# A change to a kernel

A Trainium2 kernel in Tile. Each change is traced through the code before it is run; then its result is given, and at the end why.

## The reference

~~~python
import numpy as np
import jax
import jax.numpy as jnp
def _softmax(x, axis=-1):
    return jax.nn.softmax(x, axis=axis)
def _gelu(x):
    return jax.nn.gelu(x, approximate=True)
def _silu(x):
    return jax.nn.silu(x)
def _sigmoid(x):
    return jax.nn.sigmoid(x)
def _layernorm(x, axis=-1, eps=1e-5):
    m = jnp.mean(x, axis=axis, keepdims=True)
    v = jnp.var(x, axis=axis, keepdims=True)
    return (x - m) / jnp.sqrt(v + eps)
def _scatter_add(tgt, idx, src, axis=0):
    return tgt.at[idx].add(src)
def _segment_sum(src, seg, n):
    return jax.ops.segment_sum(src, seg, n)
kernel_name = 'mk_conv_preact_d2_conv_nchw256_f5fdcb'
def setup_inputs(seed: int = 0):
    np.random.seed(seed)
    _w = jnp.asarray
    def _rec_inputs():
        import jax
        import jax.numpy as jnp
        _gk = jax.random.key(seed)
        x = -0.0002023 + 1 * jax.random.normal(jax.random.fold_in(_gk, 1), (8, 256, 56, 56), jnp.float32)
        return x
    x = _rec_inputs()
    def _L0_conv_setup():
        import jax, jax.numpy as jnp
        import numpy as np
        K = 7
        PAD = 3
        G = 16
        key = jax.random.key(seed)
        ks = jax.random.split(key, 5)
        B, C, H, W = (8, 256, 56, 56)
        Cr = C // 4
        return {'x': jax.random.normal(ks[0], (B, C, H, W), dtype=jnp.float32), 'w_reduce': jax.random.normal(ks[1], (Cr, C), dtype=jnp.float32) * 0.05, 'b_reduce': jax.random.normal(ks[2], (Cr,), dtype=jnp.float32) * 0.05, 'w_span': jax.random.normal(ks[3], (K * K * G, Cr), dtype=jnp.float32) * 0.05, 'b_span': jax.random.normal(ks[4], (K * K * G,), dtype=jnp.float32) * 0.05}
    _L0_conv_all = _L0_conv_setup()
    _L0_conv_in = {k: v for k, v in _L0_conv_all.items() if k in ('w_reduce', 'b_reduce', 'w_span', 'b_span', )}
    del _L0_conv_all
    def _L1_conv_setup():
        import jax, jax.numpy as jnp
        import numpy as np
        from jax import lax
        BN_EPS = 1e-05
        def ternary_quantize(x):
            mx, mn = (jnp.max(x), jnp.min(x))
            lo = mn + (mx - mn) / 3
            hi = mx - (mx - mn) / 3
            return jnp.where(x < lo, -1.0, jnp.where(x > hi, 1.0, 0.0)).astype(x.dtype)
        def noised_tri_conv(x, w):
            tw = w - jnp.mean(w)
            tq = ternary_quantize(tw)
            out = lax.conv_general_dilated(x, tq, window_strides=(1, 1), padding=((1, 1), (1, 1)), dimension_numbers=('NCHW', 'OIHW', 'NCHW'))
            center = tq[:, :, 1, 1]
            extra = lax.stop_gradient(jnp.einsum('bchw,oc->bohw', x, center))
            return out + extra
        def batch_norm_train(x, gamma, beta):
            mean = jnp.mean(x, axis=(0, 2, 3), keepdims=True)
            var = jnp.var(x, axis=(0, 2, 3), keepdims=True)
            xhat = (x - mean) * lax.rsqrt(var + BN_EPS)
            return xhat * gamma[None, :, None, None] + beta[None, :, None, None]
        key = jax.random.key(seed)
        k = jax.random.split(key, 7)
        C = 256
        x = jax.random.normal(k[0], (16, C, 56, 56), dtype=jnp.float32)
        w1 = jax.random.normal(k[1], (C, C, 3, 3), dtype=jnp.float32) * 0.05
        w2 = jax.random.normal(k[2], (C, C, 3, 3), dtype=jnp.float32) * 0.05
        g1 = jax.random.uniform(k[3], (C,), dtype=jnp.float32, minval=0.5, maxval=1.5)
        b1 = jax.random.normal(k[4], (C,), dtype=jnp.float32) * 0.1
        g2 = jax.random.uniform(k[5], (C,), dtype=jnp.float32, minval=0.5, maxval=1.5)
        b2 = jax.random.normal(k[6], (C,), dtype=jnp.float32) * 0.1
        return {'x': x, 'w1': w1, 'w2': w2, 'g1': g1, 'b1': b1, 'g2': g2, 'b2': b2}
    _L1_conv_all = _L1_conv_setup()
    _L1_conv_in = {k: v for k, v in _L1_conv_all.items() if k in ('w1', 'w2', 'g1', 'b1', 'g2', 'b2', )}
    del _L1_conv_all
    return {
        "x": x,
        "L0_conv_w_reduce": _L0_conv_in["w_reduce"],
        "L0_conv_b_reduce": _L0_conv_in["b_reduce"],
        "L0_conv_w_span": _L0_conv_in["w_span"],
        "L0_conv_b_span": _L0_conv_in["b_span"],
        "L1_conv_w1": _L1_conv_in["w1"],
        "L1_conv_w2": _L1_conv_in["w2"],
        "L1_conv_g1": _L1_conv_in["g1"],
        "L1_conv_b1": _L1_conv_in["b1"],
        "L1_conv_g2": _L1_conv_in["g2"],
        "L1_conv_b2": _L1_conv_in["b2"],
    }
def reference(x, L0_conv_w_reduce, L0_conv_b_reduce, L0_conv_w_span, L0_conv_b_span, L1_conv_w1, L1_conv_w2, L1_conv_g1, L1_conv_b1, L1_conv_g2, L1_conv_b2):
    import jax
    import jax.numpy as jnp
    def _L0_conv_ref(x, w_reduce, b_reduce, w_span, b_span):
        import jax, jax.numpy as jnp
        import numpy as np
        K = 7
        PAD = 3
        G = 16
        B, C, H, W = x.shape
        ker = jnp.einsum('bchw,oc->bohw', x, w_reduce) + b_reduce[None, :, None, None]
        ker = jnp.einsum('bchw,oc->bohw', ker, w_span) + b_span[None, :, None, None]
        ker = ker.reshape(B, G, 1, K * K, H, W)
        xp = jnp.pad(x, ((0, 0), (0, 0), (PAD, PAD), (PAD, PAD)))
        patches = jnp.stack([xp[:, :, i:i + H, j:j + W] for i in range(K) for j in range(K)], axis=2)
        patches = patches.reshape(B, G, C // G, K * K, H, W)
        out = (ker * patches).sum(axis=3)
        return out.reshape(B, C, H, W)
    def _L1_conv_ref(x, w1, w2, g1, b1, g2, b2):
        import jax, jax.numpy as jnp
        import numpy as np
        from jax import lax
        BN_EPS = 1e-05
        def ternary_quantize(x):
            mx, mn = (jnp.max(x), jnp.min(x))
            lo = mn + (mx - mn) / 3
            hi = mx - (mx - mn) / 3
            return jnp.where(x < lo, -1.0, jnp.where(x > hi, 1.0, 0.0)).astype(x.dtype)
        def noised_tri_conv(x, w):
            tw = w - jnp.mean(w)
            tq = ternary_quantize(tw)
            out = lax.conv_general_dilated(x, tq, window_strides=(1, 1), padding=((1, 1), (1, 1)), dimension_numbers=('NCHW', 'OIHW', 'NCHW'))
            center = tq[:, :, 1, 1]
            extra = lax.stop_gradient(jnp.einsum('bchw,oc->bohw', x, center))
            return out + extra
        def batch_norm_train(x, gamma, beta):
            mean = jnp.mean(x, axis=(0, 2, 3), keepdims=True)
            var = jnp.var(x, axis=(0, 2, 3), keepdims=True)
            xhat = (x - mean) * lax.rsqrt(var + BN_EPS)
            return xhat * gamma[None, :, None, None] + beta[None, :, None, None]
        out1 = noised_tri_conv(x, w1)
        out1 = batch_norm_train(out1, g1, b1)
        out1 = jax.nn.relu(out1)
        out2 = noised_tri_conv(out1, w2)
        out2 = batch_norm_train(out2, g2, b2)
        return jax.nn.relu(out1 + out2)
    def _gn(v, G=32, eps=1e-5):
        B_, C_, H_, W_ = v.shape
        g = v.reshape(B_, G, C_ // G, H_, W_)
        m = jnp.mean(g, axis=(2, 3, 4), keepdims=True)
        s = jnp.var(g, axis=(2, 3, 4), keepdims=True)
        return ((g - m) / jnp.sqrt(s + eps)).reshape(v.shape)
    def _ln_c(v, eps=1e-6):
        m = jnp.mean(v, axis=1, keepdims=True)
        s = jnp.var(v, axis=1, keepdims=True)
        return (v - m) / jnp.sqrt(s + eps)
    def _ln_t(v, eps=1e-5):
        m = jnp.mean(v, axis=-1, keepdims=True)
        s = jnp.var(v, axis=-1, keepdims=True)
        return (v - m) / jnp.sqrt(s + eps)
    def _to_tokens(v):
        B_, C_, H_, W_ = v.shape
        return v.reshape(B_, C_, H_ * W_).transpose(0, 2, 1)
    def _from_tokens(t, like):
        B_, C_, H_, W_ = like.shape
        return t.transpose(0, 2, 1).reshape(B_, C_, H_, W_)
    x = x + _L0_conv_ref(_gn(x), L0_conv_w_reduce, L0_conv_b_reduce, L0_conv_w_span, L0_conv_b_span)
    x = x + _L1_conv_ref(_gn(x), L1_conv_w1, L1_conv_w2, L1_conv_g1, L1_conv_b1, L1_conv_g2, L1_conv_b2)
    return x
~~~

## The kernel

This version passes the check below. Parts that the changes do not touch are left out, as marked.

~~~python
from contextlib import ExitStack
import concourse.bass as bass
import concourse.tile as tile
from concourse import mybir, bass_isa
from concourse._compat import with_exitstack
F32 = mybir.dt.float32
F32R = mybir.dt.float32r
AF = mybir.ActivationFunctionType
ALU = mybir.AluOpType
AX = mybir.AxisListType
PSUM = bass.MemoryType.PSUM
DRAM = bass.MemoryType.DRAM
P = 128
B, C, H, W = 8, 256, 56, 56
HW = H * W
CT = C // P
K, PAD, G = 7, 3, 16
KK = K * K
CR = C // 4
GN_EPS = 1e-5
BN_EPS = 1e-5
CH = P // 2
NCQ = C // CH
GQ = G // NCQ
GP = GQ // 2
HH = H // 2
NHW = HH * W
PY, PX = 3, 8
TY, TX = 10, W // PX
NP = PY * PX
NT = 2 * (TY - 1) * TX
NE = 2 * TX
QY, QX = PY + K - 1, PX + K - 1
NQ = QY * QX
LEAD = (PY - 1) * QX + PX - 1
WL = LEAD + NQ
NK = 4
NX = TX - NK
HQ = TY * PY + K - 1
RP = NK * P
SR = HH // 4
NSP = SR * QX
UNITS = ((0, 3, 0), (3, 3, 0), (6, 2, 0), (8, 4, 2), (12, 4, 1), (16, 4, 2), (20, 4, 1))
NU = GP * len(UNITS)
PER_ROW = (2, 1, 2, 1, 2, 1, 2, 1, 2, 0)
NQB = 4
QLEAD = 2
NCB = 4
NC = NHW // NCB
WT = 6
HT = H // 4 // 2
HR = 4 * HT
NH = HR * W
NM = HT * W
RAW = HR + 1
WP = W + 2
SCALE = 6.0
ORDER = (1, 2, 3, 4, 0, 5)
# ... lines 59 to 62 left out
):
    nc = tc.nc
    out = out.rearrange("b c h w -> b c (h w)")
    const = ctx.enter_context(tc.tile_pool(name="const", bufs=1))
    small = ctx.enter_context(tc.tile_pool(name="small", bufs=2))
    dram = ctx.enter_context(tc.tile_pool(name="dram", bufs=1, space=DRAM))
    def scratch(name):
        return [[dram.tile([P, HW], F32, tag=f"{name}_{b}_{t}", name=f"{name}_{b}_{t}")
                 for t in range(CT)] for b in range(B)]
    x1_d, y1_d, y2_d = scratch("x1d"), scratch("y1d"), scratch("y2d")
    wq_d = [dram.tile([P, WT * CT * 3 * C], F32, tag=f"wqd{i}", name=f"wqd{i}") for i in range(2)]
    xt_d = [[dram.tile([HQ * QX, RP], F32, tag=f"xtd{i}_{c}", name=f"xtd{i}_{c}")
             for c in range(NCQ)] for i in range(2)]
    def const_tile(shape, name):
        return const.tile(shape, F32, tag=name, name=name)
    def loaded(shape, name, src):
        t_ = const_tile(shape, name)
        nc.scalar.dma_start(t_, src)
        return t_
    grp_sb = loaded([P, P], "grp_sb", grp)
    g1_sb, b1_sb, g2_sb, b2_sb = (
# ... lines 84 to 86 left out
    nc1, nc2 = (const_tile([P, CT], name) for name in ("nc1", "nc2"))
    mv2 = const_tile([P, B, NCQ, 2], "mv2")
    gn2h = const_tile([P, B, NCQ, 2], "gn2h")
    gn2 = const_tile([P, B, CT, 2], "gn2")
    def rstd_of(var, eps, name):
        n = var.shape[1]
        ve = small.tile([P, n], F32, tag=f"rs_ve{n}", name=f"ve_{name}")
        nc.vector.tensor_scalar(ve, var, eps, None, ALU.add)
        sq = small.tile([P, n], F32, tag=f"rs_sq{n}", name=f"sq_{name}")
        nc.scalar.activation(sq, ve, AF.Sqrt)
        r0 = small.tile([P, n], F32, tag=f"rs_r0{n}", name=f"r0_{name}")
        nc.vector.reciprocal(r0, sq)
        e = small.tile([P, n], F32, tag=f"rs_e{n}", name=f"e_{name}")
# ... lines 100 to 102 left out
        r = small.tile([P, n], F32, tag=f"rs_r{n}", name=f"r_{name}")
        nc.vector.tensor_tensor(r, r0, e, ALU.mult)
        return r
    def image_stats(st, xt, j):
        nc.vector.bn_stats(st[:, j, :], xt[:, j * NC:(j + 1) * NC])
    def group_norm_params(mv, dst, psum_tile, name):
        n = mv.shape[1]
        ps = psum_tile(f"gnp_{name}")
        nc.tensor.matmul(ps[:, :2 * n], grp_sb, mv.rearrange("p n s -> p (n s)"),
                         start=True, stop=True)
        yield
        gm = small.tile([P, n, 2], F32, tag=f"gn_gm{n}", name=f"gm_{name}")
        nc.vector.tensor_copy(gm.rearrange("p n s -> p (n s)"), ps[:, :2 * n])
        d = small.tile([P, n], F32, tag=f"gn_d{n}", name=f"d_{name}")
        nc.vector.tensor_tensor(d, mv[:, :, 0], gm[:, :, 0], ALU.subtract)
        nc.vector.tensor_tensor(d, d, d, ALU.mult)
        ps2 = psum_tile(f"gnp2_{name}")
        nc.tensor.matmul(ps2[:, :n], grp_sb, d, start=True, stop=True)
        yield
        var = small.tile([P, n], F32, tag=f"gn_var{n}", name=f"var_{name}")
        nc.vector.tensor_tensor(var, ps2[:, :n], gm[:, :, 1], ALU.add)
        rs = rstd_of(var, GN_EPS, name)
        nc.vector.tensor_copy(dst[:, :, 0], rs)
        nc.vector.scalar_tensor_tensor(dst[:, :, 1], gm[:, :, 0], -1.0, rs, ALU.mult, ALU.mult)
    def batch_norm_params(stats, shift, gamma, beta, name):
        mv = small.tile([P, CT, 2], F32, tag="bn_mv", name=f"bmv_{name}")
        nc.vector.tensor_reduce(mv, stats, AX.X, ALU.add)
        nc.vector.tensor_scalar(mv, mv, 1.0 / (B * HW), None, ALU.mult)
        d = small.tile([P, CT], F32, tag="bn_d", name=f"bd_{name}")
        nc.vector.tensor_tensor(d, mv[:, :, 0], mv[:, :, 0], ALU.mult)
# ... lines 133 to 139 left out
        nc.vector.tensor_tensor(bi, beta, bi, ALU.subtract)
        return sc, bi
    def quantize(dst, w_dram, qp, psum_tile, name):
        nf = CT * 9 * C
        def col(n):
            return qp.tile([P, 1], F32, tag=n, name=f"{n}_{name}")
        ones = qp.tile([P, P], F32, tag="ones", name=f"ones_{name}")
        nc.vector.memset(ones, 1.0)
        w = qp.tile([P, 3, CT, 3, C], F32, tag="w", name=f"w_{name}")
        u = qp.tile([P, WT, CT, 3, C], F32, tag="u", name=f"u_{name}")
        g1 = qp.tile([P, CT, 3, C], F32, tag="g1", name=f"g1_{name}")
# ... lines 151 to 157 left out
        nc.vector.tensor_reduce(mn, flat, AX.X, ALU.min)
        nc.vector.tensor_scalar(mn, mn, -1.0, None, ALU.mult)
        amx, amn = col("amx"), col("amn")
        nc.gpsimd.partition_all_reduce(amx, mx, P, bass_isa.ReduceOp.max)
        nc.gpsimd.partition_all_reduce(amn, mn, P, bass_isa.ReduceOp.max)
        ps = psum_tile(f"sum_{name}")
# ... lines 164 to 176 left out
        nc.vector.tensor_tensor(hi, amx, th, ALU.subtract)
        def row(v):
            return v.rearrange("p t k o -> p (t k o)")
        g = [row(u[:, 0]), row(g1), row(u[:, WT - 1])]
# ... lines 181 to 194 left out
    def conv_phase(stack, i, src_d, norm, stats, shift, dst_d):
        wqp = stack.enter_context(tc.tile_pool(name=f"wq{i}p", bufs=1))
        wq = wqp.tile([P, WT, CT, 3, C], F32R, tag="wq", name=f"wq_{i}")
        nc.sync.dma_start(wq.rearrange("p w t k o -> p (w t k o)").bitcast(F32), wq_d[i - 1])
        pad = stack.enter_context(tc.tile_pool(name=f"pad{i}", bufs=1))
        planes = stack.enter_context(tc.tile_pool(name=f"planes{i}", bufs=8))
        wk = stack.enter_context(tc.tile_pool(name=f"wk{i}", bufs=1))
        ps_c = stack.enter_context(tc.tile_pool(name=f"ps_c{i}", bufs=4, space=PSUM))
        xp = pad.tile([P, 4, CT, HT + 1, WP], F32, tag="xp", name=f"xp_{i}")
        nc.gpsimd.memset(xp, 0.0)
        def load(n):
            b, h = n // 2, n % 2
            raws = []
            for t in range(CT):
                raw = wk.tile([P, RAW * W], F32, tag=f"raw{t}", name=f"raw{i}_{n}_{t}")
                r0 = h * (H - RAW)
                nc.sync.dma_start(raw, src_d[b][t][:, r0 * W:(r0 + RAW) * W])
                raws.append(raw)
            return raws
        def temp(name, tag, bufs):
            return wk.tile([P, CT, HT * WP], F32, tag=tag, bufs=bufs, name=name)
        def transform(n, raws, out):
# ... lines 217 to 226 left out
            def d(k):
                return xp[:, k % 4, :, k // 4:k // 4 + HT, :].rearrange("p t r w -> p t (r w)")
            def lin(dst, x, c, y):
                nc.vector.scalar_tensor_tensor(dst, x, c, y, ALU.mult, ALU.add)
            def keep(k, r):
                hi, lo = (planes.tile([P, CT, HT * WP], F32R, tag=f"pl{j}",
                                      name=f"pl{i}_{n}_{k}_{j}") for j in range(2))
                nc.scalar.copy(hi, r)
                nc.vector.tensor_tensor(lo, r, hi.bitcast(F32), ALU.subtract)
                out[k] = [v.rearrange("p t (r w) -> p t r w", w=WP) for v in (hi, lo)]
            def tmp(name):
                return temp(f"{name}{i}_{n}", "ta", 4)
            def res(k):
                return temp(f"r{k}{i}_{n}", "tr", 4)
# ... lines 241 to 274 left out
        def statistics(n, y):
            if n == 0:
                mv = small.tile([P, CT, 2], F32, tag="sh_mv", name=f"sh_mv{i}")
                for to in range(CT):
                    st = small.tile([P, 6], F32, tag=f"sh_st{to}", name=f"sh_st{i}_{to}")
# ... lines 280 to 282 left out
            for to in range(CT):
                for j, f in enumerate((AF.Identity, AF.Square)):
                    dummy = wk.tile([P, NH], F32, tag="dummy", name=f"dummy{i}_{n}_{to}_{j}")
# ... lines 286 to 291 left out
        for _ in transform(0, raws, nxt):
            pass
        raws = load(1)
        for n in range(2 * B):
# ... lines 296 to 302 left out
            y = wk.tile([P, CT, NH], F32, tag="y", bufs=2, name=f"y{i}_{n}")
            yr = [y.rearrange("p o (r k w) -> p o k r w", k=4, w=W)[:, :, k] for k in range(4)]
            def row_of(k, x, c, z, op):
                for to in range(CT):
                    nc.vector.scalar_tensor_tensor(yr[k][:, to], x[:, to], c, z[:, to],
                                                   ALU.mult, op)
            def half(name):
                return wk.tile([P, CT, HT, W], F32, tag=name, name=f"{name}{i}_{n}")
            m = {}
            for k in ORDER:
                ps = ps_c.tile([P, CT, 512], F32, tag="conv", name=f"c{i}_{n}_{k}")
                for to in range(CT):
                    c, last = 0, CT * 3 * 2 - 1
                    for t in range(CT):
                        for dx in range(3):
                            for part in cur[k]:
                                nc.tensor.matmul(
                                    ps[:, to, :NM], wq[:, k, t, dx, to * P:(to + 1) * P],
                                    part[:, t, :, dx:dx + W], start=(c == 0), stop=(c == last))
                                c += 1
                m[k] = ps[:, :, :NM].rearrange("p o (r w) -> p o r w", w=W)
                next(done, None)
                if k in (2, 4):
                    e = half("e")
                    nc.scalar.copy(e, m[k])
                if k == 2:
                    s, d = half("s"), half("d")
                    nc.vector.tensor_tensor(s, m[1], e, ALU.add)
                    nc.vector.tensor_tensor(d, m[1], e, ALU.subtract)
                elif k == 4:
                    s2, d2 = half("s2"), half("d2")
                    nc.vector.tensor_tensor(s2, m[3], e, ALU.add)
# ... lines 335 to 337 left out
                    for z, z2, c in ((s, s2, 0.5), (d, d2, 4.0)):
                        flat, flat2 = (v.rearrange("p o r w -> p (o r w)") for v in (z, z2))
                        nc.vector.scalar_tensor_tensor(flat, flat2, c, flat,
                                                       ALU.mult, ALU.subtract)
                elif k == 0:
                    row_of(0, m[0], 1.5, s, ALU.add)
                elif k == 5:
                    row_of(3, m[5], 6.0, d, ALU.add)
                next(steps, None)
            for _ in steps:
                pass
# ... lines 349 to 351 left out
        for _ in done:
            pass
    with ExitStack() as ph1:
        ps_p = ph1.enter_context(tc.tile_pool(name="ps_p", bufs=2, space=PSUM))
        ps_a = ph1.enter_context(tc.tile_pool(name="ps_a", bufs=2, space=PSUM))
        def ps_tile(name):
            return ps_p.tile([P, 2, 512], F32, tag="ps", name=name)
        def ps_flat(name):
            return ps_tile(name).rearrange("p a f -> p (a f)")
        xpool = ph1.enter_context(tc.tile_pool(name="xpool", bufs=2 * NCQ - 1))
        fix = ph1.enter_context(tc.tile_pool(name="fix", bufs=1))
        work = ph1.enter_context(tc.tile_pool(name="work", bufs=2))
        def load_x(b, c, j):
            if j == 0:
                xs[b, c] = xpool.tile([P, NHW], F32, tag="x", name=f"x_{b}_{c}")
            part = slice(j * NHW // 2, (j + 1) * NHW // 2)
            nc.sync.dma_start(xs[b, c][:, part], x[b, c, :, part])
        def gn1_stats(b, c, j):
            if j == 0:
                gst1[c] = small.tile([P, NCB, 6], F32, tag="gn_st", name=f"st_{b}_{c}")
                if c == 0:
                    mvs[b] = small.tile([P, NCQ, 2], F32, tag="gn_mv", name=f"mv_{b}")
            image_stats(gst1[c], xs[b, c], j)
            if j == NCB - 1:
                nc.vector.bn_aggr(mvs[b][:, c, :], gst1[c].rearrange("p n s -> p (n s)"))
        def params(b):
            dst = small.tile([P, NCQ, 2], F32, tag="gn1", name=f"gn1_{b}")
            yield from group_norm_params(mvs.pop(b), dst, ps_flat, f"a{b}")
            ps = ps_flat(f"br_{b}")
            for c in range(NCQ):
                nc.vector.tensor_scalar(
                    wrn[:, c, :].rearrange("p (i r) -> p i r", i=2),
                    wr[:, c, :].unsqueeze(1).to_broadcast([P, 2, CR]),
                    dst[:, c, 0:1], None, ALU.mult)
                for i in range(2):
                    nc.tensor.matmul(ps[i * CR:(i + 1) * CR, :1], wr[:CH, c, :], dst[:CH, c, 1:2],
                                     start=(c == 0), stop=(c == NCQ - 1))
            edge = small.tile([P, 2, NCQ], F32, tag="gn1e", name=f"gn1e_{b}")
            for j in range(2):
                nc.vector.tensor_scalar(edge[:, j], dst[:, :, 1], side_sb[:, j:j + 1], None, ALU.mult)
            prm[b], prm_edge[b] = dst, edge
            yield
            nc.vector.tensor_tensor(brn, br, ps[:, :1], ALU.add)
        gst1, mvs = {}, {}
        prm, prm_edge, xs = {}, {}, {}
        for c in range(NCQ):
            for j in range(2):
                load_x(0, c, j)
        def fixed(shape, name, src=None):
            t_ = fix.tile(shape, F32, tag=name, name=name)
            if src is not None:
                nc.scalar.dma_start(t_, src)
            return t_
        ident_sb = fixed([P, P], "ident_sb", ident)
        half_sb = fixed([P, 2], "half_sb", half)
        wr, wrn = fixed([P, NCQ, CR], "wr"), fixed([P, NCQ, 2 * CR], "wrn")
        br, brn = fixed([P, 1], "br"), fixed([P, 1], "brn")
        for j in range(2):
            nc.scalar.dma_start(br[j * CR:(j + 1) * CR, :], b_red)
            nc.scalar.dma_start(wr[j * CH:(j + 1) * CH], w_red.rearrange("(t p) o -> p t o", p=CH))
        wl = fixed([P, NCQ, GP, WL], "wl", w_line)
        bt = fixed([NQ, NCQ, GQ, NP], "bt", b_tile)
        kr = [fixed([P, PX, NT + (NE if py == 0 else 0)], f"kr{py}") for py in range(PY)]
        side_sb = fixed([P, 2], "side_sb", side)
        xn = fixed([P, NK, SR, QX], "xn")
        nc.gpsimd.memset(xn, 0.0)
        xe = [fixed([P, NX, HQ, QX], f"xe{i}") for i in range(2)]
# ... lines 419 to 421 left out
        for d in (d for ds in xt_d for d in ds):
            for r0, n in ((0, PAD), (PAD + HH, HQ - PAD - HH)):
                e = n * QX * RP // P
                nc.sync.dma_start(
                    bass.AP(d[:].tensor, d[:].offset + r0 * QX * RP, [[e, P], [1, e]]), zero[:, :e])
        def reduce(b, py):
            n = len(range(py, HH, PY))
            for i0 in range(0, n, TY // 2):
                m = min(TY // 2, n - i0)
                ps = ps_tile(f"pk_{b}_{py}_{i0}")
                r0 = i0 * PY + py
                for c in range(NCQ):
                    for h in range(2):
                        rows = slice(h * CH, (h + 1) * CH)
                        src = xs[b, c].rearrange("p (r w) -> p r w", w=W)
                        nc.tensor.matmul(ps[:, h, :m * W], wrn[rows, c, :],
                                         src[rows, r0:r0 + (m - 1) * PY + 1:PY, :],
                                         start=(c == 0), stop=(c == NCQ - 1))
                src = ps[:, :, :m * W].rearrange("p h (k x) -> p h x k", x=PX)
                whole = min(m, TY - 1 - i0)
                nc.scalar.activation(
                    kr[py][:, :, :NT].rearrange("p x (h k) -> p h x k", h=2)
                    [:, :, :, i0 * TX:(i0 + whole) * TX],
                    src[:, :, :, :whole * TX], AF.Identity, bias=brn)
                if whole < m:
                    nc.scalar.activation(
                        kr[py][:, :, NT:].rearrange("p x (h k) -> p h x k", h=2),
                        src[:, :, :, whole * TX:], AF.Identity, bias=brn)
        PLACES = ((PAD, 0, PX, 0), (0, PX - PAD, PAD, -1), (PAD + PX, 0, PAD, 1))
        def spread(dst, src, k0, nk, scale, bias):
            v = src.rearrange("p (r k j) -> p k r j", k=TX, j=PX)
            for x0, j0, n, d in PLACES:
                i, f = max(k0 + d, 0), min(k0 + d + nk, TX)
                nc.gpsimd.tensor_scalar(
                    dst[:, i - d - k0:f - d - k0, :, x0:x0 + n], v[:, i:f, :, j0:j0 + n],
                    scale, bias, ALU.mult, ALU.add)
        def surround(b, c):
            dst, p = xe[c % 2], prm[b]
            around = work.tile([P, 2, PAD * W], F32, tag="xa", name=f"xa_{b}_{c}")
            nc.sync.dma_start(around.rearrange("p s f -> p (s f)"), x_around[b, c])
            for part in (0, 1, None, 2, 3):
                if part is None:
                    for j, r0 in enumerate((0, PAD + HH)):
                        spread(dst[:, :, r0:r0 + PAD], around[:, j], NK, NX,
                               p[:, c, 0:1], prm_edge[b][:, j, c:c + 1])
                else:
                    r0 = part * SR
                    spread(dst[:, :, PAD + r0:PAD + r0 + SR], xs[b, c][:, r0 * W:(r0 + SR) * W],
                           NK, NX, p[:, c, 0:1], p[:, c, 1:2])
                yield
        def prep(b):
            for c in range(NCQ):
                d = xt_d[b % 2][c][:]
                def store(src, row, o=None, d=d):
                    n = src.shape[0]
                    if o is None:
                        src, to = src.rearrange("p k c -> p (k c)"), [[1, RP]]
                    else:
                        to = [[P, NK], [1, CH]]
                    nc.sync.dma_start(
                        bass.AP(d.tensor, d.offset + row * QX * RP + (o or 0), [[RP, n]] + to), src)
                for s in range(HH // SR):
                    spread(xn, xs[b, c][:, s * SR * W:(s + 1) * SR * W], 0, NK,
                           prm[b][:, c, 0:1], prm[b][:, c, 1:2])
                    yield
                    pt = ps_a.tile([P, 512], F32, tag="pt", name=f"pt_{b}_{c}_{s}")
                    for k in range(NK):
                        nc.tensor.transpose(pt[:NSP, k * P:(k + 1) * P],
                                            xn[:, k].rearrange("p r x -> p (r x)"), ident_sb)
                    stg = work.tile([P, NK, P], F32, tag="stg", name=f"stg_{b}_{c}_{s}")
                    nc.scalar.copy(stg[:NSP].rearrange("p k c -> p (k c)"), pt[:NSP, :RP])
                    tasks.append(lambda stg=stg, s=s: store(stg[:NSP], PAD + s * SR))
                    e = PAD * QX
                    if s == 0:
                        tasks.append(lambda stg=stg: store(stg[:e, :, CH:], PAD + HH, 0))
                    elif s == HH // SR - 1:
                        tasks.append(lambda stg=stg: store(stg[NSP - e:NSP, :, :CH], 0, CH))
                    yield
        tasks = []
        def transfer(n=1):
            while tasks and n:
                tasks.pop(0)()
                n -= 1
        def load_q(b, c, ty):
            q = qpool.tile([P, TX, P], F32, tag="q", name=f"q_{b}_{c}_{ty}")
            d = xt_d[b % 2][c][:]
            src = bass.AP(d.tensor, d.offset + PY * ty * QX * RP, [[RP, NQ], [1, RP]])
            nc.sync.dma_start(q[:NQ, :NK].rearrange("p k c -> p (k c)"), src)
            return q
        def transpose_q(b, c, ty):
            pt = ps_a.tile([P, 512], F32, tag="pt", name=f"ptq_{b}_{c}_{ty}")
            for k in range(NX):
                nc.tensor.transpose(
                    pt[:NQ, k * P:(k + 1) * P],
                    xe[c % 2][:, k, PY * ty:PY * ty + QY].rearrange("p r x -> p (r x)"), ident_sb)
            nc.scalar.copy(loads[b, c, ty][:NQ, NK:].rearrange("p k c -> p (k c)"),
                           pt[:NQ, :NX * P])
        def views(a):
            n = NT * GQ * NP
            return (a[:NQ, :n].rearrange("q (t f) -> q t f", t=NT),
                    a[:NQ, n:].rearrange("q (t f) -> q t f", t=NE))
        def generate(b, c, a):
            whole, rest = (v.rearrange("q t (g p) -> q g p t", g=GQ) for v in views(a))
            for u in range(NU):
                gp, (p0, n, na) = u // len(UNITS), UNITS[u % len(UNITS)]
                ps = ps_tile(f"pg_{b}_{c}_{u}")
                nt = NT + (NE if p0 < PX else 0)
                nv, g0 = n - na, 2 * gp
                order = list(range(nv, n)) + list(range(nv))
                for j in order:
                    py, px = (p0 + j) // PX, (p0 + j) % PX
                    o = LEAD - py * QX - px
                    for i in range(2):
                        rows = slice(i * CR, (i + 1) * CR)
                        if j < nv:
                            dst = ps[:NQ, i, j:nv * nt:nv]
                        else:
                            dst = ps[:NQ, i, j * nt:(j + 1) * nt]
                        nc.tensor.matmul(dst, wl[rows, c, gp, o:o + NQ], kr[py][rows, px, :],
                                         start=True, stop=True)
                for j in range(nv, n):
                    for i in range(2):
                        nc.scalar.activation(
                            whole[:, g0 + i, p0 + j], ps[:NQ, i, j * nt:(j + 1) * nt],
                            AF.Identity, bias=bt[:, c, g0 + i, p0 + j:p0 + j + 1])
                for dst, t0, t1 in ((whole, 0, NT), (rest, NT, nt)):
                    if t0 < t1:
                        nc.vector.tensor_tensor(
                            dst[:, g0:g0 + 2, p0:p0 + nv].rearrange("q g p t -> q g t p"),
                            ps[:NQ, :, t0 * nv:t1 * nv].rearrange("q i (t p) -> q i t p", p=nv),
                            bt[:, c, g0:g0 + 2, p0:p0 + nv].unsqueeze(2).to_broadcast(
                                [NQ, 2, t1 - t0, nv]),
                            ALU.add)
                if c == NCQ - 1 and b + 1 < B and gp == GP - 1 and p0 + n in (PX, 2 * PX, NP):
                    reduce(b + 1, (p0 + n) // PX - 1)
                yield
        def apply_row(b, c, a, ty):
            ps = ps_a.tile([P, 512], F32, tag="pa", name=f"pa_{b}_{c}_{ty}")
            q = loads.pop((b, c, ty))
            whole, rest = views(a)
            if ty < TY - 1:
                av, n, t0, t1 = whole, NP, ty * TX, (TY - 1 + ty) * TX
            else:
                av, n, t0, t1 = rest, PX, 0, TX
            for k in range(TX):
                for h, t in enumerate((t0, t1)):
                    for g in range(GP):
                        o = h * CH + g * 32
                        nc.tensor.matmul(ps[o:o + 32, k * 2 * n:(k + 1) * 2 * n],
                                         q[:NQ, k, o:o + 32],
                                         av[:, t + k, g * 2 * n:(g + 1) * 2 * n],
                                         start=True, stop=True)
            return ps, n
        def pick_out(b, c, ty, ps, n):
            even, odd = (ps[:, :TX * 2 * n].rearrange("c (k h p) -> c k h p", k=TX, h=2)
                         [:, :, h] for h in range(2))
            inv = work.tile([P, TX, NP], F32, tag="inv", bufs=3, name=f"inv_{b}_{c}_{ty}")
            iv = inv[:, :, :n]
            nc.scalar.activation(iv, even, AF.Copy, scale=half_sb[:, 0:1])
            nc.vector.scalar_tensor_tensor(iv, odd, half_sb[:, 1:2], iv, ALU.mult, ALU.add)
            y, m = ty * PY, n // PX
            xv = xs[b, c][:, y * W:(y + m) * W].rearrange("p (y t x) -> p y t x", t=TX, x=PX)
            nc.gpsimd.tensor_tensor(
                xv, xv, iv.rearrange("p t (y x) -> p y t x", x=PX), ALU.add)
        queue = [(b, c, ty) for b in range(B) for c in range(NCQ) for ty in range(TY)]
        loads = {}
        def prefetch():
            if queue:
                k = queue.pop(0)
                loads[k] = load_q(*k)
        def store_x1(b, c, h):
            nc.sync.dma_start(
                x1_d[b][c // 2][c % 2 * CH:(c % 2 + 1) * CH, h * NHW:(h + 1) * NHW],
                xs[b, c][h * CH:(h + 1) * CH])
        gst = {}
        def gn2_stats(b, c, ty):
            if ty == 1:
                gst[b, c] = (small.tile([P, NCB, 6], F32, tag="gn_st2", name=f"st2_{b}_{c}"), 0)
            st, j = gst[b, c]
            while j < NCB and ((j + 1) * NC <= ty * PY * W or ty == TY):
                image_stats(st, xs[b, c], j)
                j += 1
            gst[b, c] = (st, j)
            if ty == TY:
                nc.vector.bn_aggr(mv2[:, b, c, :], st.rearrange("p n s -> p (n s)"))
        newest = {}
        def pin(start=False):
            here = nc.cur_bb.bb.instructions
            fresh = []
            for i in reversed(here):
                if newest.get("all") is i:
                    break
                fresh.append(i)
            newest["all"] = here[-1]
            for i in reversed(fresh):
                if i.engine in newest and not start:
                    tc.add_manual_dep(
                        i, newest[i.engine].name,
                        mybir.DependencyInfo(mybir.DependencyClass.NoSync,
                                             mybir.DependencyReason.DATA),
                        reason="order of the text")
                newest[i.engine] = i
        for c in range(NCQ):
            for j in range(NCB):
                gn1_stats(0, c, j)
        for _ in params(0):
            pass
        for py in range(PY):
            reduce(0, py)
        for _ in prep(0):
            transfer(len(tasks))
        apool = ph1.enter_context(tc.tile_pool(name="apool", bufs=1))
        def matrices(m):
            return (apool if m % 2 == 0 else apool1).tile(
                [P, (NT * NP + NE * PX) * GQ], F32, tag=f"a{m % 2}", name=f"a_{m}")
        a_next = matrices(0)
        with tc.tile_pool(name="qp", bufs=1) as qp:
            quantize(wq_d[0], w1, qp, ps_flat, "w1")
            for _ in generate(0, 0, a_next):
                pass
            quantize(wq_d[1], w2, qp, ps_flat, "w2")
        apool1 = ph1.enter_context(tc.tile_pool(name="apool1", bufs=1))
        qpool = ph1.enter_context(tc.tile_pool(name="qpool", bufs=NQB))
        quarters = [(b, c) for b in range(B) for c in range(NCQ)]
        X_AT = (0, 1, 4, 5, 7, 8, 14, 15)
        STRIPS_AT = 23
        for _ in range(NQB):
            prefetch()
        for _ in surround(0, 0):
            pass
        rows = [(b, c, ty) for b, c in quarters for ty in range(TY)]
        for k in rows[:QLEAD]:
            transpose_q(*k)
        pin(start=True)
        last = None
        strips = iter(())
        for m, (b, c) in enumerate(quarters):
            a = a_next
            gen = iter(())
            if m + 1 < len(quarters):
                a_next = matrices(m + 1)
                gen = generate(*quarters[m + 1], a_next)
                around = surround(*quarters[m + 1])
            more = b + 1 < B
            for ty in range(TY):
                r = c * TY + ty
                if last is not None and ty in (2, 3):
                    store_x1(*last, ty - 2)
                elif more and r in X_AT:
                    load_x(b + 1, X_AT.index(r) // 2, X_AT.index(r) % 2)
                transfer(2)
                row = apply_row(b, c, a, ty)
                prefetch()
                if m * TY + ty + QLEAD < len(rows):
                    transpose_q(*rows[m * TY + ty + QLEAD])
                if more and r >= 20:
                    if r == 20:
                        norm = params(b + 1)
                    next(norm, None)
                if ty == 1 and last is not None:
                    gn2_stats(*last, TY)
                elif ty >= 2:
                    gn2_stats(b, c, ty - 1)
                if more and 4 <= r < 20:
                    gn1_stats(b + 1, (r - 4) // NCB, (r - 4) % NCB)
                pick_out(b, c, ty, *row)
                for _ in range(PER_ROW[ty]):
                    next(gen, None)
                if more and r == STRIPS_AT:
                    strips = prep(b + 1)
                next(strips, None)
                if ty % 2 == 0 and m + 1 < len(quarters):
                    next(around)
                pin()
            for _ in gen:
                pass
            last = b, c
        gn2_stats(*last, TY)
        for h in range(2):
            store_x1(*last, h)
        for _ in group_norm_params(mv2.rearrange("p b t s -> p (b t) s"),
                                   gn2h.rearrange("p b t s -> p (b t) s"), ps_flat, "gn2"):
            pass
        for h in range(2):
            rows = slice(h * CH, (h + 1) * CH)
            nc.vector.tensor_copy(gn2[rows], gn2h[rows, :, h::2, :])
    with ExitStack() as ph2:
        def norm_x1(dst, src, b, t):
            nc.scalar.activation(dst, src, AF.Identity,
                                 bias=gn2[:, b, t, 1:2], scale=gn2[:, b, t, 0:1])
        conv_phase(ph2, 1, x1_d, norm_x1, st1, nc1, y1_d)
    sc1, bi1 = batch_norm_params(st1, nc1, g1_sb, b1_sb, "bn1")
    with ExitStack() as ph3:
        def norm_y1(dst, src, b, t):
            nc.scalar.activation(dst, src, AF.Relu, bias=bi1[:, t:t + 1], scale=sc1[:, t:t + 1])
        conv_phase(ph3, 2, y1_d, norm_y1, st2, nc2, y2_d)
    sc2, bi2 = batch_norm_params(st2, nc2, g2_sb, b2_sb, "bn2")
    with tc.tile_pool(name="fin", bufs=2) as fin:
        for b in range(B):
            for t in range(CT):
                y1 = fin.tile([P, HW], F32, tag="y1", name=f"y1f_{b}_{t}")
                nc.sync.dma_start(y1, y1_d[b][t])
                y2 = fin.tile([P, HW], F32, tag="y2", name=f"y2f_{b}_{t}")
                nc.sync.dma_start(y2, y2_d[b][t])
                x1 = fin.tile([P, HW], F32, tag="x1", bufs=3, name=f"x1f_{b}_{t}")
# ... lines 727 to 732 left out
def kernel(x, L0_conv_w_reduce, L0_conv_b_reduce, L0_conv_w_span, L0_conv_b_span,
# ... lines 734 to 737 left out
    def per_channel(v):
        return np.ascontiguousarray(np.asarray(v).reshape(CT, P).T)
    def conv_weight(w):
        return np.ascontiguousarray(np.asarray(w).reshape(C, C, 9).transpose(1, 2, 0))
    def by_quarter(v):
        return np.ascontiguousarray(v.reshape(B, NCQ, CH, 2, -1).transpose(0, 1, 3, 2, 4)
                                    .reshape(B, NCQ, P, -1))
    xh = np.asarray(x)
    around = np.zeros((B, C, 2, 2, PAD, W), np.float32)
# ... lines 747 to 759 left out
    ins = {
# ... lines 761 to 772 left out
        "grp": np.tile(np.kron(np.eye(CH // 8), np.full((8, 8), 1.0 / 16.0)),
# ... lines 774 to 780 left out
    for name, a in ins.items():
        arrays[f"in_{name}"] = a
        args.append(nc.dram_tensor(f"in_{name}", a.shape, mybir.dt.from_np(a.dtype),
                                   kind="ExternalInput").ap())
    args.append(nc.dram_tensor("out_y", (B, C, H, W), F32, kind="ExternalOutput").ap())
# ... lines 786 to 790 left out
~~~

## The check

Each version is built for the chip and then run in the instruction-level simulator with its race detector on. The run must end, and the outputs must be finite and agree with the reference within bounds. A version can fail by a data race, a semaphore race, a deadlock, NaN or inf, wrong values, a read of memory that it has not written, or a refusal by the build. The simulator fills memory that was never written with NaN and refuses most reads of bytes that still belong to an earlier tile. Tile gives a tile its slot at its first write; tiles of one tag take their slots in the order in which the code first writes them, while other ready work may be reordered; a deadlock over slots is found when the kernel is built.

## Change 1, to the kernel above

~~~diff
--- before.py
+++ after.py
@@ -42,9 +42,9 @@
 NSP = SR * QX
 UNITS = ((0, 3, 0), (3, 3, 0), (6, 2, 0), (8, 4, 2), (12, 4, 1), (16, 4, 2), (20, 4, 1))
 NU = GP * len(UNITS)
-PER_ROW = (2, 1, 2, 1, 2, 1, 2, 1, 2, 0)
+PER_STEP = (3, 3, 3, 3, 2)
+NS = len(PER_STEP)
 NQB = 4
-QLEAD = 2
 NCB = 4
 NC = NHW // NCB
 WT = 6
@@ -116,6 +116,7 @@
         d = small.tile([P, n], F32, tag=f"gn_d{n}", name=f"d_{name}")
         nc.vector.tensor_tensor(d, mv[:, :, 0], gm[:, :, 0], ALU.subtract)
         nc.vector.tensor_tensor(d, d, d, ALU.mult)
+        yield
         ps2 = psum_tile(f"gnp2_{name}")
         nc.tensor.matmul(ps2[:, :n], grp_sb, d, start=True, stop=True)
         yield
@@ -356,6 +357,8 @@
         ps_a = ph1.enter_context(tc.tile_pool(name="ps_a", bufs=2, space=PSUM))
         def ps_tile(name):
             return ps_p.tile([P, 2, 512], F32, tag="ps", name=name)
+        def ps_one(name):
+            return ps_a.tile([P, 512], F32, tag="pt", name=name)
         def ps_flat(name):
             return ps_tile(name).rearrange("p a f -> p (a f)")
         xpool = ph1.enter_context(tc.tile_pool(name="xpool", bufs=2 * NCQ - 1))
@@ -376,20 +379,22 @@
                 nc.vector.bn_aggr(mvs[b][:, c, :], gst1[c].rearrange("p n s -> p (n s)"))
         def params(b):
             dst = small.tile([P, NCQ, 2], F32, tag="gn1", name=f"gn1_{b}")
-            yield from group_norm_params(mvs.pop(b), dst, ps_flat, f"a{b}")
-            ps = ps_flat(f"br_{b}")
+            yield from group_norm_params(mvs.pop(b), dst, ps_one, f"a{b}")
             for c in range(NCQ):
                 nc.vector.tensor_scalar(
                     wrn[:, c, :].rearrange("p (i r) -> p i r", i=2),
                     wr[:, c, :].unsqueeze(1).to_broadcast([P, 2, CR]),
                     dst[:, c, 0:1], None, ALU.mult)
-                for i in range(2):
-                    nc.tensor.matmul(ps[i * CR:(i + 1) * CR, :1], wr[:CH, c, :], dst[:CH, c, 1:2],
-                                     start=(c == 0), stop=(c == NCQ - 1))
             edge = small.tile([P, 2, NCQ], F32, tag="gn1e", name=f"gn1e_{b}")
             for j in range(2):
                 nc.vector.tensor_scalar(edge[:, j], dst[:, :, 1], side_sb[:, j:j + 1], None, ALU.mult)
             prm[b], prm_edge[b] = dst, edge
+            yield
+            ps = ps_one(f"br_{b}")
+            for c in range(NCQ):
+                for i in range(2):
+                    nc.tensor.matmul(ps[i * CR:(i + 1) * CR, :1], wr[:CH, c, :], dst[:CH, c, 1:2],
+                                     start=(c == 0), stop=(c == NCQ - 1))
             yield
             nc.vector.tensor_tensor(brn, br, ps[:, :1], ALU.add)
         gst1, mvs = {}, {}
@@ -484,19 +489,18 @@
                     spread(xn, xs[b, c][:, s * SR * W:(s + 1) * SR * W], 0, NK,
                            prm[b][:, c, 0:1], prm[b][:, c, 1:2])
                     yield
-                    pt = ps_a.tile([P, 512], F32, tag="pt", name=f"pt_{b}_{c}_{s}")
+                    pt = ps_one(f"pt_{b}_{c}_{s}")
                     for k in range(NK):
                         nc.tensor.transpose(pt[:NSP, k * P:(k + 1) * P],
                                             xn[:, k].rearrange("p r x -> p (r x)"), ident_sb)
                     stg = work.tile([P, NK, P], F32, tag="stg", name=f"stg_{b}_{c}_{s}")
                     nc.scalar.copy(stg[:NSP].rearrange("p k c -> p (k c)"), pt[:NSP, :RP])
-                    tasks.append(lambda stg=stg, s=s: store(stg[:NSP], PAD + s * SR))
+                    tasks.append(lambda stg=stg, s=s, store=store: store(stg[:NSP], PAD + s * SR))
                     e = PAD * QX
                     if s == 0:
-                        tasks.append(lambda stg=stg: store(stg[:e, :, CH:], PAD + HH, 0))
+                        tasks.append(lambda stg=stg, store=store: store(stg[:e, :, CH:], PAD + HH, 0))
                     elif s == HH // SR - 1:
-                        tasks.append(lambda stg=stg: store(stg[NSP - e:NSP, :, :CH], 0, CH))
-                    yield
+                        tasks.append(lambda stg=stg, store=store: store(stg[NSP - e:NSP, :, :CH], 0, CH))
         tasks = []
         def transfer(n=1):
             while tasks and n:
@@ -509,7 +513,7 @@
             nc.sync.dma_start(q[:NQ, :NK].rearrange("p k c -> p (k c)"), src)
             return q
         def transpose_q(b, c, ty):
-            pt = ps_a.tile([P, 512], F32, tag="pt", name=f"ptq_{b}_{c}_{ty}")
+            pt = ps_one(f"ptq_{b}_{c}_{ty}")
             for k in range(NX):
                 nc.tensor.transpose(
                     pt[:NQ, k * P:(k + 1) * P],
@@ -595,7 +599,7 @@
                 xs[b, c][h * CH:(h + 1) * CH])
         gst = {}
         def gn2_stats(b, c, ty):
-            if ty == 1:
+            if (b, c) not in gst:
                 gst[b, c] = (small.tile([P, NCB, 6], F32, tag="gn_st2", name=f"st2_{b}_{c}"), 0)
             st, j = gst[b, c]
             while j < NCB and ((j + 1) * NC <= ty * PY * W or ty == TY):
@@ -630,6 +634,7 @@
             reduce(0, py)
         for _ in prep(0):
             transfer(len(tasks))
+        transfer(len(tasks))
         apool = ph1.enter_context(tc.tile_pool(name="apool", bufs=1))
         def matrices(m):
             return (apool if m % 2 == 0 else apool1).tile(
@@ -643,55 +648,58 @@
         apool1 = ph1.enter_context(tc.tile_pool(name="apool1", bufs=1))
         qpool = ph1.enter_context(tc.tile_pool(name="qpool", bufs=NQB))
         quarters = [(b, c) for b in range(B) for c in range(NCQ)]
-        X_AT = (0, 1, 4, 5, 7, 8, 14, 15)
-        STRIPS_AT = 23
+        rows = [(b, c, ty) for b, c in quarters for ty in range(TY)]
+        STATS_AT, PARAMS_AT, STRIPS_AT = 2, 10, 12
         for _ in range(NQB):
             prefetch()
         for _ in surround(0, 0):
             pass
-        rows = [(b, c, ty) for b, c in quarters for ty in range(TY)]
-        for k in rows[:QLEAD]:
+        for k in rows[:NQB]:
             transpose_q(*k)
         pin(start=True)
         last = None
-        strips = iter(())
+        strips = norm = iter(())
         for m, (b, c) in enumerate(quarters):
             a = a_next
-            gen = iter(())
+            gen = around = iter(())
             if m + 1 < len(quarters):
                 a_next = matrices(m + 1)
                 gen = generate(*quarters[m + 1], a_next)
                 around = surround(*quarters[m + 1])
             more = b + 1 < B
-            for ty in range(TY):
-                r = c * TY + ty
-                if last is not None and ty in (2, 3):
-                    store_x1(*last, ty - 2)
-                elif more and r in X_AT:
-                    load_x(b + 1, X_AT.index(r) // 2, X_AT.index(r) % 2)
+            for s in range(NS):
+                n = c * NS + s
+                if more and n == PARAMS_AT:
+                    norm = params(b + 1)
+                if more and n == STRIPS_AT:
+                    strips = prep(b + 1)
+                if more and n < 2 * NCQ:
+                    load_x(b + 1, n // 2, n % 2)
                 transfer(2)
-                row = apply_row(b, c, a, ty)
-                prefetch()
-                if m * TY + ty + QLEAD < len(rows):
-                    transpose_q(*rows[m * TY + ty + QLEAD])
-                if more and r >= 20:
-                    if r == 20:
-                        norm = params(b + 1)
-                    next(norm, None)
-                if ty == 1 and last is not None:
+                step = [(ty, apply_row(b, c, a, ty)) for ty in (2 * s, 2 * s + 1)]
+                for _ in step:
+                    prefetch()
+                if last is not None and s == 0:
+                    for h in range(2):
+                        store_x1(*last, h)
+                next(norm, None)
+                if last is not None and s == 1:
                     gn2_stats(*last, TY)
-                elif ty >= 2:
-                    gn2_stats(b, c, ty - 1)
-                if more and 4 <= r < 20:
-                    gn1_stats(b + 1, (r - 4) // NCB, (r - 4) % NCB)
-                pick_out(b, c, ty, *row)
-                for _ in range(PER_ROW[ty]):
+                if s > 0:
+                    gn2_stats(b, c, 2 * s)
+                if more and STATS_AT <= n < STATS_AT + 2 * NCQ:
+                    for j in range(2 * (n - STATS_AT), 2 * (n - STATS_AT) + 2):
+                        gn1_stats(b + 1, j // NCB, j % NCB)
+                for ty, row in step:
+                    pick_out(b, c, ty, *row)
+                for _ in range(PER_STEP[s]):
                     next(gen, None)
-                if more and r == STRIPS_AT:
-                    strips = prep(b + 1)
+                for k in rows[(m * NS + s) * 2 + NQB:(m * NS + s) * 2 + NQB + 2]:
+                    transpose_q(*k)
                 next(strips, None)
-                if ty % 2 == 0 and m + 1 < len(quarters):
-                    next(around)
+                for _ in range((2, 2, 1, 0, 0)[s]):
+                    next(around, None)
+                next(norm, None)
                 pin()
             for _ in gen:
                 pass
~~~

### Trace

1. The diff, hunk by hunk.
 - Constants: `PER_ROW` and `QLEAD` go; `PER_STEP = (3, 3, 3, 3, 2)` and `NS = 5` come.
 - `group_norm_params`: one more `yield` between the `d` products and `ps2`.
 - `ps_one`: a [P, 512] PSUM tile, pool `ps_a`, tag "pt".
 - `params`: uses `ps_one`; the `br` matmuls move behind a new yield.
 - `prep`: one yield per strip instead of two; lambdas bind `store`.
 - `gn2_stats`: creates `gst` when the key is missing.
 - After `prep(0)`: a final `transfer`.
 - Main loop: two rows per step, transposes lead by four rows, new times for loads, stats, params and strips.

2. Removed names. The printed uses of `PER_ROW`, `QLEAD` and `X_AT` are all in the replaced loop. `generate` has NU = 2*7 = 14 units, and PER_STEP sums to 14. `s` and `n` at kernel scope are shadowed by locals in `prep`, `views` and `generate`.

3. PSUM space. `ps_p` is 2 slots of 2 banks = 4. `ps_a` has "pt" and "pa" with 2 banks each = 4. The total is 8 of 8, with no new tag. The params views need columns `:8`, `:4` and `:1`, inside 512.

4. Do two open rows exhaust "pa"? Each step applies rows 2s and 2s+1 before either `pick_out`, so exactly two slots are held. The next step's first `apply_row` waits for the ACT and Vector reads of the previous step, which come earlier in the pinned text. No PE instruction after that wait is needed by those reads, so there is no cycle.

5. q slots, NQB = 4. The start prefetches rows 0..3 and transposes the same four. Step index i = m*NS+s pops rows 2i and 2i+1, prefetches 2i+4 and 2i+5 into the slots just released, then transposes `rows[2i+4:2i+6]`, whose keys are in `loads`. At the last steps the slice is empty and the queue is empty too. The numbers match.

6. Does a transpose read `xe` before `surround` is done? At s=3 the rows are ty 0 and 1 of quarter m+1. `surround` has five yields, and (2, 2, 1, 0, 0) advances it five times, so part 3 is written at s=2. The reuse of the other `xe` at s=0 of m follows the last transposes of m-1, made at its s=2.

7. Batch timeline, n = 5c+s. Loads at n=0..7 bring half n%2 of quarter n//2. Stats at n=2 read chunks 0 and 1 of quarter 0 (columns 0..783, loaded at n=0); n=3 reads chunks 2 and 3, loaded at n=1; n=9 ends quarter 3, loaded by n=7. `mvs.pop` comes at n=10, after `bn_aggr`.

8. `params` advances twice a step: at n=10 the first matmul, then gm and d; at n=11 `ps2`, then rstd, `wrn`, `edge` and `prm`; at n=12 the `br` matmuls, then `brn`. `prep(b+1)` first runs at n=12, after `prm` is set. `reduce(b+1, 0)` is inside unit 9 of `generate(b, 3)`, run while quarter (b,2) is current. Units 9..11 fall at s=3, n=13; `wrn` and `brn` are ready. Unit 9 is also the last reader of `kr[0]`, before its `reduce` overwrites it.

9. "pt" with `params` holding a slot. At n=10 the gnp tile stays live across two `transpose_q` tiles. The second can take the slot freed by the first's `nc.scalar.copy`. Even under strict rotation it would wait for the gm `tensor_copy`, which needs only the earlier gnp matmul and earlier Vector work. No later PE instruction feeds that copy. The same holds for `ps2` at n=11 and br at n=12, so no deadlock. The br groups write partitions 0..63 and 64..127; the Trainium skill's PSUM page puts the accumulation bits per bank and 32-partition quadrant, so the two starts do not clear each other.

10. x slots: 2*NCQ-1 = 7. Tile (b+1,2) at n=4 takes the slot of (b-1,3), stored at n=0 and last read at n=1. Tile (b+1,3) at n=6 needs that of (b,0). Its store is at n=5, but `gn2_stats(*last, TY)` is at s=1, n=6, and stands after `load_x` in the text. Is this a deadlock? The load sits on sync and waits for a Vector read. That read needs the gpsimd adds of n=4 and Vector instructions of n≤5, whose rows were loaded to q by earlier sync transfers. `pin` chains per engine only, so Vector is not behind the sync load. The stats then release the slot. This is a delay and not a cycle.

11. Strips. `prep` has 16 yields: nexts 1..8 at n=12..19, 9..17 at n=0..8 of the next batch, so it ends before the new `prep` at n=12. Quarter 0: strip 0's tasks are appended at n=13, strip 3's at n=16 and issued by `transfer(2)` at n=17. The first `load_q(b+1,0,0)` is at n=18 and needs strip 3's edge rows; they are issued. Quarter 1 ends at n=0', issued at 1', prefetched at 3'. Quarter 2 ends at 4', issued at 5', prefetched at 8'. Quarter 3: 8', 9', 13'.

12. Issue on sync is not completion; the skill's DMA page says two DMAs on a queue are unordered without a semaphore. Are these guarded? `xt_d` are Tile DRAM tiles reached through `d.tensor` on both sides, and the tracker that sets semaphores sees each store before the load in the text.

13. Late binding. A strip's tasks may now run after the generator has begun the next `c`. `store=store` in each lambda, with `d=d` inside `store`, keeps the old destination; `e` is always 42. At most two tasks arrive per step and two leave at the next, so a stg is stored before the next is written, and two slots suffice. For `prep(0)` the last strip's tasks come with no further yield; the new `transfer(len(tasks))` issues them.

14. Raw x versus in-place add. Spreads of quarter 1 end at n=19 and its `pick_out` starts at 5'; quarter 2's end at 3' against 10'; quarter 3's end at 7' against 15'. `surround(b+1,0)` reads at n=15..17, before 0'. No modified value is normalised.

15. gn2 statistics: at step s, rows 0..2s-1 are picked and `gn2_stats(b, c, 2*s)` admits only chunks ending by 2s*168. At s=1, 336 < 392, so only the entry is made. The "gn_st2", "gn1" and "gn1e" tiles live across at most two generations, within bufs=2.

16. `xt_d` parity: prep(b+1) stores from n=14, while the last load of batch b-1 from that buffer was issued in its own batch. Left-out lines (`quantize`, `rstd_of`) are unchanged by the diff.

17. Weighing. No fault was found. The riskiest access is `load_x(b+1, 3, 0)` at n=6, ahead in the text of the last reader of its slot; the per-engine chain `if i.engine in newest` leaves Vector free to finish it. The second is the first `load_q` at n=18, closed by `transfer(2)` at n=17. The forecast is a pass.

Verdict before the run: it passes the check (chance of passing: 86 in 100).

### Result

The version passed the check. It also gave the right result on a Trainium2 chip.

## Why change 1 passed

A near version produced NaN or inf:

~~~text
NonfiniteError: xtd0_0_113 has 21504 nan elements, 33.33333333333333%
~~~

From that version to this one:

~~~diff
--- before.py
+++ after.py
@@ -496,10 +496,10 @@
                     stg = work.tile([P, NK, P], F32, tag="stg", name=f"stg_{b}_{c}_{s}")
                     nc.scalar.copy(stg[:NSP].rearrange("p k c -> p (k c)"), pt[:NSP, :RP])
-                    tasks.append(lambda stg=stg, s=s: store(stg[:NSP], PAD + s * SR))
+                    tasks.append(lambda stg=stg, s=s, store=store: store(stg[:NSP], PAD + s * SR))
                     e = PAD * QX
                     if s == 0:
-                        tasks.append(lambda stg=stg: store(stg[:e, :, CH:], PAD + HH, 0))
+                        tasks.append(lambda stg=stg, store=store: store(stg[:e, :, CH:], PAD + HH, 0))
                     elif s == HH // SR - 1:
-                        tasks.append(lambda stg=stg: store(stg[NSP - e:NSP, :, :CH], 0, CH))
+                        tasks.append(lambda stg=stg, store=store: store(stg[NSP - e:NSP, :, :CH], 0, CH))
         tasks = []
         def transfer(n=1):
@@ -635,4 +635,5 @@
         for _ in prep(0):
             transfer(len(tasks))
+        transfer(len(tasks))
         apool = ph1.enter_context(tc.tile_pool(name="apool", bufs=1))
         def matrices(m):
@@ -682,4 +683,5 @@
                     for h in range(2):
                         store_x1(*last, h)
+                next(norm, None)
                 if last is not None and s == 1:
                     gn2_stats(*last, TY)
@@ -698,6 +700,5 @@
                 for _ in range((2, 2, 1, 0, 0)[s]):
                     next(around, None)
-                for _ in range(2):
-                    next(norm, None)
+                next(norm, None)
                 pin()
             for _ in gen:
~~~

The change drops the second `yield` per strip in `prep`. A strip's tasks are now appended just before the generator runs on, and after strip 3 it runs into the next `c`. That iteration rebinds `store`, with the next quarter's `d` as default, before `transfer` pops the old tasks. `store=store` in each lambda fixes the function when the task is made. This rule comes from the code (Python looks a closure name up at the call).

The near version lacks it, so strip 3 of quarter 0 goes to quarter 1's DRAM tile. In `xtd0_0`, rows PAD+21 = 24 to 30 stay unwritten. A `load_q` reads 9 of the tile's rows: 126*512 = 64512 elements. `ty` = 5 ends at row 23. `ty` = 6 reads 18 to 26, of which 24 to 26 are missing: 3*14*512 = 21504, or 33.33 %, exactly the message's count. The lost edge store falls on rows filled from `zero`, so it would give wrong values and no NaN.

The kernel before the change was protected by its second `yield`: the tasks ran before `store` was rebound. The extra `transfer(len(tasks))` and the moved `next(norm, None)` do not explain the message. Without that transfer, the tasks of quarter 3's last strip would run at n=0 with the right `store`.

The trace in hindsight. The forecast was right. Step 13 decided it: it asks about tasks that run after the generator enters the next `c` and closes the question with `store=store`. It did not derive the unwritten rows 24 to 30. Steps 7, 8, 10, 11 and 14 recount correctly, among them strip 3's tasks appended at n=16, issued at n=17, and the first `load_q` at n=18. Step 2 is wrong in one detail: the use `rows[:QLEAD]` stands before the loop, in a line that the diff also replaces, so nothing follows from it. Step 12 rested on a guess about how Tile tracks accesses made through `d.tensor`. The pass under the race detector settles that for this run, and it settles the slot waits of steps 9 and 10, since the build found no deadlock. The run on the chip also gave the right result.

To carry over. When a yield is removed from a generator that queues deferred closures, check for each closure which names it looks up at the call and whether the generator rebinds them before the queue is drained, also at the loop's last trip.
